# Four-head graph attention encoder and decoder with MLPs, norms, neighbour averaging

A Trainium2 kernel in raw Bass, and a series of changes to it. Each change is traced through the code, then its result is given.

Eight passes each take one pair of heads and one chunk of 2048 columns, and run over 32 row tiles in cycles of eight, with four slots in `ering`, `mask_w` and `vx`. SP brings masks and stored tiles, ScalarE makes the exponentials of scaled tanh, VectorE multiplies them by the mask, and TensorE accumulates them in PSUM against weights that Pool prepares in `vx`. In the first four passes the tiles in `KEPT` are also written to `e_d` as fp16 high and low parts, and the last four passes load them again instead of computing them. Between the two halves an encoder MLP with batch norm runs in place on `agg`, and a decoder, layer norm and a neighbour average follow at the end. All order between engines comes from counted semaphores, with thresholds computed by helpers such as `made`, `kept` and `halves`.

## The inputs

The reference program's inputs, by name, type and shape:

~~~text
x: float32 [4096, 256]
adj: float32 [4096, 4096]
L0_gnn_W: float32 [4, 64, 64]
L0_gnn_V: float32 [4, 2, 64, 1]
L0_gnn_enc_bn_gamma: float32 [256]
L0_gnn_enc_bn_beta: float32 [256]
L0_gnn_enc_mlp_W: float32 [256, 256]
L0_gnn_enc_mlp_b: float32 [256]
L0_gnn_enc_mlp_bn_gamma: float32 [256]
L0_gnn_enc_mlp_bn_beta: float32 [256]
L0_gnn_dec_mlp_W: float32 [256, 256]
L0_gnn_dec_mlp_b: float32 [256]
L0_gnn_dec_mlp_bn_gamma: float32 [256]
L0_gnn_dec_mlp_bn_beta: float32 [256]
~~~

## The kernel

This version passes the check below. Parts that the changes do not touch are left out, as marked.

~~~python
from contextlib import ExitStack
import concourse.bass as bass
from concourse import mybir
ALU = mybir.AluOpType
ACT = mybir.ActivationFunctionType
F32 = mybir.dt.float32
F16 = mybir.dt.float16
F8 = mybir.dt.float8e4
ds = bass.ds
P = 128
N = 4096
F = 256
H = 4
D = F // H
NT = N // P
NB = F // P
HP = 2
CH = 2048
NCH = N // CH
BK = 512
NC = N // BK
PASSES = NCH * NB
RING = 4
CYCLE = 8
ITS = NT // CYCLE
EPS_BN = 1e-6
EPS_LN = 1e-5
EPS_NORM = 1e-12
TINY = 1e-30
SCALE = 2048.0
KEPT = [0, 3, 6]
SPLIT = [2, 5]
MADE = [u for u in range(CYCLE) if u not in KEPT]
ALL = list(range(CYCLE))
GI = 512
NG = N // GI
GT = GI // P
def build(nc, xT, x, adjT, W, WT, V, enc_g, enc_b, encm_WT, encm_bias, encm_g, encm_b,
          decm_WT, decm_bias, decm_g, decm_b, out):
    adj8 = nc.dram_tensor("adj8", [N, N // 4], F32, kind="Internal").ap()
    f1_d = nc.dram_tensor("f1_d", [H, N], F32, kind="Internal").ap()
    e_d = nc.dram_tensor("e_d", [PASSES * ITS * len(KEPT) * P, 2 * HP * CH], F16, kind="Internal").ap()
    den_d = nc.dram_tensor("den_d", [H, N], F32, kind="Internal").ap()
    rec_d = nc.dram_tensor("rec_d", [H, N], F32, kind="Internal").ap()
    with ExitStack() as ctx:
        def sb(name, shape, dt=F32):
            return ctx.enter_context(nc.sbuf_tensor(name, shape, dt))
        def sem(name):
            return ctx.enter_context(nc.semaphore(name))
        vals = sb("vals", [P, NT, F])
# ... lines 51 to 76 left out
        ps = ctx.enter_context(nc.psum_tensor("ps", [P, 8, BK], F32))
# ... lines 78 to 113 left out
        out_free = [sem(f"out_free{k}") for k in range(GT)]
        def first_visit(p):
            return p in (0, NB)
        def visit(p):
            return sum(first_visit(q) for q in range(p))
        def reload(p):
            return p - visit(p)
        def chunk(p):
            return (p % PASSES) // NB
        def pair(p):
            return p % NB
        def tile_of(it, u):
            return it * CYCLE + u
        def first_it(it):
            return isinstance(it, int) and it == 0
        def very_first(p, it, u):
            return p == 0 and first_it(it) and u < RING
        def computed(p):
            return ALL if p < PASSES else MADE
        def in_slot(p, u):
            return [v for v in computed(p) if v % RING == u % RING]
        def made(p, it, u):
            if p < PASSES:
                return NT * p + tile_of(it, u) + 1
            return NT * PASSES + len(MADE) * (ITS * (p - PASSES) + it) + MADE.index(u) + 1
        def kept(p, it, u):
            return len(KEPT) * (ITS * (p % PASSES) + it) + KEPT.index(u) + 1
        def splits(p, it, u):
            return len(SPLIT) * (ITS * (p - PASSES) + it) + SPLIT.index(u) + 1
        def loads(p, it, u):
            if p < PASSES:
                return reload(p) * NT // RING + it * CYCLE // RING + u // RING + 1
            us = in_slot(p, u)
            return reload(PASSES) * NT // RING + len(us) * (ITS * (p - PASSES) + it) + us.index(u) + 1
        def loaded(p, it, u):
            us = [v for v in KEPT if v % RING == u % RING]
            return len(us) * (ITS * (p - PASSES) + it) + us.index(u) + 1
        def before(p, it, u, us=None):
            mine = us(p, u) if us else [u % RING, u % RING + RING]
            if mine.index(u):
                return p, it, mine[mine.index(u) - 1]
            if first_it(it):
                return p - 1, ITS - 1, (us(p - 1, u) if us else mine)[-1]
            return p, it - 1, mine[-1]
        def halves(tiles, h=HP - 1):
            return HP * (tiles - 1) + h + 1
        def hi_lo(p):
            if p < PASSES - 1:
                return agg[:, 0, CH:N].bitcast(F16), agg[:, 1, CH:N].bitcast(F16)
            return stage[:, 0, :].bitcast(F16), stage[:, 1, :].bitcast(F16)
        def evacuations(p):
            return 4 * (p + 1) if p < PASSES else 4 * PASSES + 2 * (p + 1 - PASSES)
        def held(eng):
            eng.sem_inc(s["held"], 1)
        block = ctx.enter_context(nc.Block())
        @block.sync
        def _(sp):
# ... lines 171 to 176 left out
                    sp.dma_start(vbd[rows, b, H + h:H + h + 1], V[h, 1]).then_inc(s["w_in"], 16)
                    sp.dma_start(wm[rows, b, c:c + D], W[h]).then_inc(s["w_in"], 16)
                for k in range(4):
                    c = slice(k * N // 4, (k + 1) * N // 4)
                    sp.dma_start(xTs[:, :, c], xT.rearrange("(b p) n -> p b n", p=P)[:, :, c]).then_inc(x_in[k], 16)
                for k, v in enumerate((enc_g, enc_b, encm_bias, encm_g, encm_b, decm_bias, decm_g, decm_b)):
                    sp.dma_start(cols[:, :, k], v.rearrange("(b p) -> p b", p=P)).then_inc(s["cols_in"], 16)
            sp.dma_start(wenc[:, :, :], encm_WT.rearrange("(b p) o -> p b o", p=P)).then_inc(s["mlp_in"], 16)
            sp.dma_start(wdec[:, :, :], decm_WT.rearrange("(b p) o -> p b o", p=P)).then_inc(s["mlp_in"], 16)
            def store_f1(c):
                sp.wait_ge(s["f1_copied"], (c + 1) * NC // NCH)
                sp.dma_start(f1_d[:, c * CH:(c + 1) * CH], f1row[:, c * CH:(c + 1) * CH])\
                    .then_inc(s["f1_stored"], 16)
                sp.wait_ge(s["f1_stored"], 16 * (c + 1))
            def load_f1(p):
                for h in range(HP):
                    src = f1_d[pair(p) * HP + h:pair(p) * HP + h + 1, chunk(p) * CH:(chunk(p) + 1) * CH]
                    sp.dma_start(f1b[:, p % 2, h, :], src.to_broadcast([P, CH])).then_inc(f1_in[p % 2], 16)
            store_f1(0)
            load_f1(0)
            load_f1(1)
            def bring_adj(p, it, us=ALL):
                for u in us:
                    n = tile_of(it, u)
                    k = visit(p) * NT + n
                    if not (very_first(p, it, u) and u < 2):
                        sp.wait_ge(s["mask_conv"], k - 1)
                    sp.dma_start(stage[:, u % 2, :], adjT[ds(n * P, P), chunk(p) * CH:(chunk(p) + 1) * CH])\
                        .then_inc(stage_in[u % 2], 16)
                    if u > 0:
                        store_adj8(p, it, u - 1)
                    if very_first(p, it, u) and u == 1:
                        store_f1(1)
                    if u - 2 in KEPT:
                        store_e(p, it, u - 2)
                    if u == CYCLE - 1:
                        store_adj8(p, it, u)
                        if u - 1 in KEPT:
                            store_e(p, it, u - 1)
            def store_adj8(p, it, u):
                n = tile_of(it, u)
                sp.wait_ge(s["mask_conv"], visit(p) * NT + n + 1)
                sp.dma_start(adj8[ds(n * P, P), chunk(p) * CH // 4:(chunk(p) + 1) * CH // 4],
                             mask_w[:, u % RING, :]).then_inc(adj_stored[u % RING], 16)
            def load_masks(p, it, us=ALL):
                for u in us:
                    n = tile_of(it, u)
                    if u in computed(p):
                        sp.wait_ge(s["p_ready"], halves(made(*before(p, it, u, in_slot))))
                        sp.dma_start(mask_w[:, u % RING, :], adj8[ds(n * P, P), chunk(p) * CH // 4:(chunk(p) + 1) * CH // 4])\
                            .then_inc(mask_in[u % RING], 16)
                    else:
                        load_e(p, it, u)
                    if p < PASSES:
                        if u - RING in KEPT:
                            store_e(p, it, u - RING)
                        if u == CYCLE - 1:
                            for v in KEPT:
                                if v >= RING:
                                    store_e(p, it, v)
            def store_e(p, it, u):
                k = kept(p, it, u)
                for a, (made_it, stored) in enumerate((("hi_split", "hi_stored"), ("lo_split", "lo_stored"))):
                    sp.wait_ge(s[made_it], k)
                    sp.dma_start(e_d[ds((k - 1) * P, P), a * HP * CH:(a + 1) * HP * CH], hi_lo(p)[a])\
                        .then_inc(s[stored], 16)
            def load_e(p, it, u):
                sp.wait_ge(s["e_used"], halves(NT * p + tile_of(it, u) - RING + 1))
                sp.dma_start(ering16[:, u % RING, :], e_d[ds((kept(p, it, u) - 1) * P, P), :])\
                    .then_inc(e_loaded[u % RING], 16)
            def spread_den(p):
                sp.wait_ge(s["evacuated"], evacuations(p))
                for h in range(HP):
                    sp.dma_start(den_d[pair(p) * HP + h:pair(p) * HP + h + 1, chunk(p) * CH:(chunk(p) + 1) * CH],
                                 rden[D * h:D * h + 1, :]).then_inc(s["den_stored"], 16)
                sp.wait_ge(s["den_stored"], 32 * (p + 1))
                for h in range(HP):
                    src = den_d[pair(p) * HP + h, chunk(p) * CH:(chunk(p) + 1) * CH]
                    sp.dma_start(dsm[D * h:D * h + D, :], src.rearrange("(q c) -> q c", c=32))\
                        .then_inc(s["den_in"], 16)
            def spread_rec(p):
                sp.wait_ge(s["rec_made"], 2 * (p + 1))
                for h in range(HP):
                    dst = rec_d[pair(p) * HP + h, chunk(p) * CH:(chunk(p) + 1) * CH]
                    sp.dma_start(dst.rearrange("(q c) -> q c", c=32), rsm[D * h:D * h + D, :])\
                        .then_inc(s["rec_stored"], 16)
                sp.wait_ge(s["rec_stored"], 32 * (p + 1))
                load_rec(p)
            def load_rec(p):
                for h in range(HP):
                    src = rec_d[pair(p) * HP + h:pair(p) * HP + h + 1, chunk(p) * CH:(chunk(p) + 1) * CH]
                    sp.dma_start(rden[D * h:D * h + D, :], src.to_broadcast([D, CH])).then_inc(s["rden_in"], 16)
            for p in range(2 * PASSES):
                tiles = bring_adj if first_visit(p) else load_masks
                if p == 1:
                    for k in range(RING):
                        sp.wait_ge(adj_stored[k], 16 * NT // RING)
                if p == NB + 1:
                    for k in range(RING):
                        sp.wait_ge(adj_stored[k], 32 * NT // RING)
                if p == PASSES:
                    tiles(p, 0, (1, 2))
                    for stored in ("hi_stored", "lo_stored"):
                        sp.wait_ge(s[stored], 16 * kept(p - 1, ITS - 1, KEPT[-1]))
                tiles(p, 0, (0, 3) if p == PASSES else ALL[:RING])
                if 1 <= p <= PASSES:
                    spread_den(p - 1)
                if p == PASSES:
                    spread_rec(p - 1)
                tiles(p, 0, ALL[RING:])
                if p > PASSES:
                    sp.wait_ge(s["agg_done"], p - 1)
                    load_rec(p - 1)
                if 1 <= p < PASSES:
                    spread_rec(p - 1)
                if 1 <= p and p + 1 < 2 * PASSES:
                    sp.wait_ge(s["tanh_done"], halves(made(p - 1, ITS - 1, CYCLE - 1)))
                    load_f1(p + 1)
                with sp.Fori(1, ITS) as it:
                    tiles(p, it)
            sp.wait_ge(s["agg_done"], 2 * PASSES - 1)
            load_rec(2 * PASSES - 1)
            sp.wait_ge(s["e_used"], halves(2 * PASSES * NT))
            sp.dma_start(xn, x.rearrange("(t p) f -> p t f", p=P)).then_inc(s["xn_in"], 16)
            sp.wait_ge(s["agg_done"], 2 * PASSES)
            adj_v = adj8.rearrange("(t p) n -> p t n", p=P)
            def load_group(g, slot):
                sp.dma_start(adjg_w[:, slot, :, :], adj_v[:, :, ds(g * (GI // 4), GI // 4)]).then_inc(adjg_in[slot], 16)
            def store_group(g):
                for k in range(GT):
                    sp.wait_ge(s["y_ready"], GT * g + k + 1)
                    sp.dma_start(out[ds(g * GI + k * P, P), :], ybuf[:, k, :]).then_inc(out_free[k], 16)
            load_group(0, 0)
            load_group(1, 1)
# ... lines 311 to 320 left out
        def _(pool):
# ... lines 322 to 326 left out
            pool.affine_select(out=ident[:, :], in_=ident[:, :], compare_op=ALU.not_equal, fill=1.0,
                               base=0, pattern=[[-1, P]], channel_multiplier=1).then_inc(s["ident_set"], 1)
            pool.memset(vx[:, :, :, :], 1.0).then_inc(s["ones_set"], 1)
            pool.memset(ones16[:, :], 1.0).then_inc(s["ones_set"], 1)
# ... lines 331 to 333 left out
            def steps(p, it):
                for u in ALL:
                    n = tile_of(it, u)
                    if not very_first(p, it, u):
                        pool.wait_ge(s["e_used"], halves(NT * p + n - RING + 1))
                    v = vals[:, ds(n, 1), pair(p) * P:(pair(p) + 1) * P].rearrange("p a c -> p (a c)")
                    w, w16 = vx[:, u % RING, :, :], vx16[:, u % RING, :]
# ... lines 341 to 343 left out
                    elif u in KEPT + SPLIT:
# ... lines 345 to 356 left out
                        pool.tensor_scalar(w16[:, D:3 * D], vd[:, :], SCALE, None, ALU.mult)\
                            .then_inc(s["vx_ready"], 1)
                    else:
                        pool.tensor_copy(w[:, 0, 0:D], v[:, 0:D])
                        pool.tensor_copy(w[:, 1, D:P], v[:, D:P]).then_inc(s["vx_ready"], 1)
            for p in range(2 * PASSES):
                if p == 0:
                    pool.wait_ge(s["xw_free"], NT)
                if p == PASSES:
                    pool.wait_ge(s["e_used"], halves(NT * PASSES))
                    pool.memset(vx[:, :, :, :], 0.0).then_inc(s["vx_zero"], 1)
                    pool.wait_ge(s["vx_zero"], 1)
                    pool.wait_ge(s["tr_copied"], NT // 2)
                steps(p, 0)
                with pool.Fori(1, ITS) as it:
                    steps(p, it)
        @block.scalar
        def _(act):
            def slot_free(p, it, u, h):
                if very_first(p, it, u):
                    if u < 2:
                        act.wait_ge(s["xw_free"], u + 1)
                    else:
                        act.wait_ge(s["xw_free"], NT)
                        act.wait_ge(s["f1_copied"], NC)
                    return
                q, jt, v = before(p, it, u)
                if q >= PASSES and v in SPLIT:
                    act.wait_ge(s["split_done"], halves(splits(q, jt, v), h))
                    return
                if q >= PASSES and v in KEPT:
                    h = HP - 1
                act.wait_ge(s["e_used"], halves(NT * q + tile_of(jt, v) + 1, h))
                if q < PASSES and v in KEPT:
                    act.wait_ge(s["lo_split"], kept(q, jt, v))
            def steps(p, it, us=ALL):
                for u in us:
                    if u in computed(p):
                        for h in range(HP):
                            k = pair(p) * HP + h
                            slot_free(p, it, u, h)
                            act.activation(ering[:, u % RING, h * CH:(h + 1) * CH], f1b[:, p % 2, h, :], ACT.Tanh,
                                           bias=f2h[:, ds(tile_of(it, u), 1), k], scale=0.5)\
                                .then_inc(s["tanh_done"], 1)
                        for h in range(HP):
                            e = ering[:, u % RING, h * CH:(h + 1) * CH]
                            act.wait_ge(s["tanh_done"], halves(made(p, it, u), h))
                            act.activation(e, e, ACT.Exp, scale=0.5).then_inc(s["e_ready"], 1)
            def elu_parts(k, v, full, free, room, bank, tmp, slot, bias):
                act.wait_ge(s[full], k + 1)
                if isinstance(k, int) and k == 0:
                    for stored in ("hi_stored", "lo_stored"):
                        act.wait_ge(s[stored], 16 * kept(PASSES - 1, ITS - 1, KEPT[-1]))
                if not (isinstance(k, int) and k < 4):
                    act.wait_ge(s[room], k - 3)
                b = cols[:, v % 2, bias:bias + 1] if bias is not None else 0.0
                act.activation(tmp[:, 0, slot + v, :], ps[:, bank + v, :], ACT.Exp, bias=b)
                act.activation(tmp[:, 1, slot + v, :], ps[:, bank + v, :], ACT.Relu, bias=b).then_inc(s[free], 1)
            def bn_sqrt(k):
                act.wait_ge(s["bn_mv"], k + 1)
                act.activation(bnc[:, k, :, 0], mv[:, :, 1], ACT.Sqrt, bias=eps[:, 0:1]).then_inc(s["bn_sd"], 1)
            def encoder():
                def piece(c, v):
                    for o in range(NB):
                        elu_parts(2 * c + o, 2 * v + o, "z_full", "z_free", "h_ready", 0, tmp_enc, 0, 2)
                for c in range(2):
                    piece(c, c)
                with act.Fori(1, NC // 2) as i:
                    for v in range(2):
                        piece(2 * i + v, v)
                bn_sqrt(1)
                with act.Fori(0, 2) as i:
                    for v in range(NC):
                        act.wait_ge(s["tr_full"], NC * i + v + 1)
                        act.activation(vals[:, ds(2 * (NC * i + v), 2), :].rearrange("p a f -> p (a f)"),
                                       ps[:, v, :], ACT.Copy).then_inc(s["tr_copied"], 1)
            def decoder():
                def y_piece(c, v):
                    for o in range(NB):
                        elu_parts(2 * c + o, 2 * v + o, "y_full", "y_free", "yc_ready", 4, tmp_dec, 4, None)
                def z_piece(c, v):
                    for o in range(NB):
                        elu_parts(2 * NC + 2 * c + o, 2 * v + o, "z_full", "z_free", "h_ready", 0, tmp_dec, 0, 5)
# ... lines 440 to 450 left out
            def affine_out(c):
                for b in range(NB):
                    a = agg[:, b, c * BK:(c + 1) * BK]
                    act.activation(a, a, ACT.Identity, scale=bnc[:, 2, b, 1:2], bias=bnc[:, 2, b, 3:4])\
                        .then_inc(s["emb_ready"], 1)
            def ln_sqrt(g):
                act.wait_ge(s["ln_aggr"], 8 * (g + 1))
                act.activation(lnsd[:, 8 * g:8 * g + 8, 0], lnmv[:, 8 * g:8 * g + 8, 1], ACT.Sqrt,
                               bias=eps[:, 1:2]).then_inc(s["ln_sd"], 1)
            def hi(g):
                act.wait_ge(s["x1_done"], 8 * (g + 1))
                act.activation(x1s[:, 8 * g:8 * g + 8, 0:F], vals[:, 8 * g:8 * g + 8, :], ACT.Copy)\
                    .then_inc(s["hi_made"], 1)
            def lo(g):
                act.wait_ge(s["d_made"], g + 1)
                act.activation(x1s[:, 8 * g:8 * g + 8, F:2 * F], dtmp[:, 8 * (g % 2):8 * (g % 2) + 8, :],
                               ACT.Copy, scale=SCALE).then_inc(s["lo_made"], 1)
# ... lines 468 to 509 left out
        def _(dve):
# ... lines 511 to 513 left out
            def f1_rows(c):
                for u in range(4):
                    dve.wait_ge(s["f1_full"], 4 * c + u + 1)
                    dve.tensor_copy(agg[0:H, 0, (4 * c + u) * BK:(4 * c + u + 1) * BK], ps[0:H, u, :])\
                        .then_inc(s["f1_copied"], 1)
# ... lines 519 to 530 left out
            f1_rows(1)
            def masks(p, it, us=ALL):
                for u in us:
                    if u not in computed(p):
                        continue
                    n = tile_of(it, u)
                    slot = u % RING
                    if first_visit(p):
                        dve.wait_ge(stage_in[u % 2], 16 * (visit(p) * NT // 2 + it * CYCLE // 2 + u // 2 + 1))
                        if not very_first(p, it, u):
                            dve.wait_ge(adj_stored[slot], 16 * (visit(p) * NT // RING + it * CYCLE // RING + u // RING))
                        held(dve)
                        dve.tensor_copy(mask[:, slot, :], stage[:, u % 2, :], saturate=False)\
                            .then_inc(s["mask_conv"], 1)
                        dve.wait_ge(s["mask_conv"], visit(p) * NT + n + 1)
                    else:
                        dve.wait_ge(mask_in[slot], 16 * loads(p, it, u))
                    for h in range(HP):
                        e = ering[:, slot, h * CH:(h + 1) * CH]
                        dve.wait_ge(s["e_ready"], halves(made(p, it, u), h))
                        held(dve)
                        if p < PASSES:
                            dve.tensor_tensor(e, e, mask[:, slot, :], ALU.mult).then_inc(s["p_ready"], 1)
                        else:
                            dve.scalar_tensor_tensor(out=e, in0=e, scalar=SCALE, in1=mask[:, slot, :],
                                                     op0=ALU.mult, op1=ALU.mult).then_inc(s["p_ready"], 1)
                    if p < PASSES and u in KEPT:
                        keep(p, it, u)
                    if p >= PASSES and u in SPLIT and not (p == PASSES and first_it(it) and u < RING):
                        split(p, it, u)
            def keep(p, it, u):
# ... lines 562 to 568 left out
                else:
                    dve.wait_ge(s["hi_stored"], 16 * (k - 1))
                dve.wait_ge(s["p_ready"], halves(made(p, it, u)))
                dve.tensor_scalar(hi, e, SCALE, None, ALU.mult).then_inc(s["hi_split"], 1)
                if not first:
                    dve.wait_ge(s["lo_stored"], 16 * (k - 1))
# ... lines 575 to 577 left out
            def split(p, it, u):
# ... lines 579 to 582 left out
                for h, (e, hi, lo) in enumerate(parts):
                    dve.wait_ge(s["p_ready"], halves(made(p, it, u), h))
                    if q >= PASSES:
                        dve.wait_ge(s["e_used"], halves(NT * q + tile_of(jt, v) + 1, h))
                    dve.tensor_copy(hi, e).then_inc(s["split_step"], 1)
                for h, (e, hi, lo) in enumerate(parts):
                    dve.wait_ge(s["split_step"], halves(k, h))
                    dve.tensor_tensor(lo, e, hi, ALU.subtract).then_inc(s["split_done"], 1)
            def evacuate(p):
                if p == PASSES - 2:
                    for stored in ("hi_stored", "lo_stored"):
                        dve.wait_ge(s[stored], 16 * kept(p, ITS - 1, KEPT[-1]))
                for h in range(HP):
                    dve.wait_ge(s["e_used"], halves(NT * (p + 1), h))
                    rows = slice(D * h, D * h + D)
                    a = agg[rows, pair(p), chunk(p) * CH:(chunk(p) + 1) * CH].rearrange("p (k n) -> p k n", k=4)
                    banks = slice(4 * h, 4 * h + 4)
                    if p < PASSES:
                        dve.tensor_copy(a, ps[0:D, banks, :]).then_inc(s["evacuated"], 1)
                        dve.tensor_copy(rden[D * h:D * h + 1, :].rearrange("p (k n) -> p k n", k=4),
                                        ps[D:D + 1, banks, :]).then_inc(s["evacuated"], 1)
                    else:
                        k = HP * (p - PASSES) + h + 1
                        dve.tensor_scalar(a, ps[D * (1 - h):D * (1 - h) + D, banks, :], 1.0 / SCALE, None, ALU.mult)\
                            .then_inc(s["u_step"], 1)
                        dve.wait_ge(s["u_step"], k)
                        dve.tensor_tensor(a, ps[rows, banks, :], a, ALU.add).then_inc(s["evacuated"], 1)
            def reciprocals(p):
                dve.wait_ge(s["den_in"], 32 * (p + 1))
                dve.tensor_scalar(dsm[:, :], dsm[:, :], TINY, None, ALU.max).then_inc(s["rec_made"], 1)
                dve.wait_ge(s["rec_made"], 2 * p + 1)
                dve.reciprocal(rsm[:, :], dsm[:, :]).then_inc(s["rec_made"], 1)
            def normalise(p):
                dve.wait_ge(s["rden_in"], 32 * (p + 1))
                dve.wait_ge(s["evacuated"], evacuations(p))
                a = agg[:, pair(p), chunk(p) * CH:(chunk(p) + 1) * CH]
                if p < PASSES:
                    dve.tensor_tensor(a, a, rden[:, :], ALU.mult).then_inc(s["agg_done"], 1)
                    dve.wait_ge(s["agg_done"], p + 1)
                    for k in range(4):
                        c = chunk(p) * 4 + k
                        last = dve.bn_stats(stats[:, pair(p), c, :], agg[:, pair(p), c * BK:(c + 1) * BK])
                    return last
                dve.scalar_tensor_tensor(out=a, in0=a, scalar=1.0 / SCALE, in1=rden[:, :], op0=ALU.mult,
                                         op1=ALU.mult).then_inc(s["agg_done"], 1)
            step = [0]
            def link(ins):
                step[0] += 1
                ins.then_inc(s["bn_step"], 1)
                dve.wait_ge(s["bn_step"], step[0])
            def bn_coefficients(k, gamma, beta):
                for b in range(NB):
                    last = dve.bn_aggr(mv[:, b, :], stats[:, b, :, :].rearrange("p c s -> p (c s)"))
                last.then_inc(s["bn_mv"], 1)
                dve.wait_ge(s["bn_mv"], k + 1)
                dve.wait_ge(s["bn_sd"], k + 1)
                c = bnc[:, k, :, :]
                link(dve.reciprocal(c[:, :, 1], c[:, :, 0]))
                link(dve.tensor_tensor(c[:, :, 1], c[:, :, 1], cols[:, :, gamma], ALU.mult))
                link(dve.tensor_tensor(c[:, :, 2], mv[:, :, 0], c[:, :, 1], ALU.mult))
                link(dve.tensor_tensor(c[:, :, 3], cols[:, :, beta], c[:, :, 2], ALU.subtract))
            def h_piece(base, c, v, tmp, src, dst):
                for o in range(NB):
                    k, slot = base + 2 * c + o, 2 * v + o
                    cc = ds(c * BK, BK)
                    e, r = tmp[:, 0, slot, :], tmp[:, 1, slot, :]
                    dve.wait_ge(s["z_free"], k + 1)
                    dve.scalar_tensor_tensor(out=r, in0=e, scalar=1.0, in1=r, op0=ALU.min, op1=ALU.add)\
                        .then_inc(s["elu_step"], 1)
                    dve.wait_ge(s["z_full"], base + 2 * c + 2)
                    dve.wait_ge(s["elu_step"], 2 * k + 1)
                    dve.scalar_tensor_tensor(out=dst[:, o, cc], in0=r, scalar=-1.0, in1=src[:, o, cc],
                                             op0=ALU.add, op1=ALU.add).then_inc(s["elu_step"], 1)
                    dve.wait_ge(s["elu_step"], 2 * k + 2)
                    dve.bn_stats(stats[:, o, ds(c, 1), :], dst[:, o, cc]).then_inc(s["h_ready"], 1)
            def yc_piece(c, v):
                for o in range(NB):
                    k, slot = 2 * c + o, 4 + 2 * v + o
                    e, r = tmp_dec[:, 0, slot, :], tmp_dec[:, 1, slot, :]
                    dve.wait_ge(s["y_free"], k + 1)
                    dve.scalar_tensor_tensor(out=r, in0=e, scalar=1.0, in1=r, op0=ALU.min, op1=ALU.add)\
                        .then_inc(s["y_step0"], 1)
                    dve.wait_ge(s["y_step0"], k + 1)
                    dve.tensor_scalar(yc[:, o, ds(c * BK, BK)], r, -1.0, None, ALU.add).then_inc(s["yc_ready"], 1)
            def encoder():
                bn_coefficients(0, 0, 1)
                for cc in (slice(0, BK), slice(BK, N)):
                    for b in range(NB):
                        dve.tensor_scalar(agg[:, b, cc], agg[:, b, cc], bnc[:, 0, b, 1:2], bnc[:, 0, b, 3:4],
                                          ALU.mult, ALU.add).then_inc(s["xn_ready"], 1)
                dve.wait_ge(s["xn_ready"], 2 * NB)
                with dve.Fori(0, NC // 2) as i:
                    for v in range(2):
                        h_piece(0, 2 * i + v, v, tmp_enc, agg, agg)
                dve.wait_ge(s["h_ready"], 2 * NC)
                bn_coefficients(1, 3, 4)
                for c in range(NC):
                    for b in range(NB):
                        a = agg[:, b, c * BK:(c + 1) * BK]
                        dve.tensor_scalar(a, a, bnc[:, 1, b, 1:2], bnc[:, 1, b, 3:4], ALU.mult, ALU.add)\
                            .then_inc(s["em_ready"], 1)
            for p in range(2 * PASSES):
                if p == PASSES:
                    evacuate(p - 1)
                    masks(p, 0, (0, 1))
                    reciprocals(p - 1)
                    masks(p, 0, (2, 3))
                    normalise(p - 1).then_inc(s["stats_done"], 1)
                    dve.wait_ge(s["stats_done"], 1)
                    dve.wait_ge(s["cols_in"], 16 * 8)
                    encoder()
                    for u in SPLIT:
                        if u < RING:
                            split(p, 0, u)
                else:
                    masks(p, 0, (0,))
                    if p:
                        evacuate(p - 1)
                    masks(p, 0, (1, 2, 3))
                masks(p, 0, (4, 5, 6, 7))
                if 1 <= p < PASSES:
                    reciprocals(p - 1)
                masks(p, 1)
                if p >= 1 and p != PASSES:
                    normalise(p - 1)
                with dve.Fori(2, ITS) as it:
                    masks(p, it)
            evacuate(2 * PASSES - 1)
            normalise(2 * PASSES - 1)
            yc_piece(0, 0)
            with dve.Fori(0, NC // 2 - 1) as i:
                for v in range(2):
                    yc_piece(2 * i + v + 1, (v + 1) % 2)
                    h_piece(2 * NC, 2 * i + v, v, tmp_dec, yc, agg)
            yc_piece(NC - 1, 1)
            h_piece(2 * NC, NC - 2, 0, tmp_dec, yc, agg)
            h_piece(2 * NC, NC - 1, 1, tmp_dec, yc, agg)
            dve.wait_ge(s["h_ready"], 4 * NC)
            bn_coefficients(2, 6, 7)
            def sums(g):
                def tile_stats(j):
                    dve.wait_ge(s["sum_ready"], j + 1)
                    for t in range(2 * j, 2 * j + 2):
                        last = dve.bn_stats(lnst[:, t, :], vals[:, t, :])
                    return last
                for j in range(4 * g, 4 * g + 4):
                    dve.wait_ge(s["tr_full"], NT // 2 + j + 1)
                    dve.tensor_tensor(vals[:, 2 * j:2 * j + 2, :].rearrange("p a f -> p (a f)"), ps[:, j % 8, :],
                                      xn[:, 2 * j:2 * j + 2, :].rearrange("p a f -> p (a f)"), ALU.add)\
                        .then_inc(s["sum_ready"], 1)
                    if j > 4 * g:
# ... lines 734 to 737 left out
            def norm(g):
                dve.wait_ge(s["ln_sd"], g + 1)
                t8 = slice(8 * g, 8 * g + 8)
                dve.reciprocal(lnsd[:, t8, 1], lnsd[:, t8, 0]).then_inc(s["ln_rec"], 1)
                dve.wait_ge(s["ln_rec"], g + 1)
                dve.wait_ge(s["ln_aggr"], 8 * (g + 1))
                for t in range(8 * g, 8 * g + 8):
                    dve.tensor_scalar(vals[:, t, :], vals[:, t, :], lnmv[:, t, 0:1], lnsd[:, t, 1:2],
                                      ALU.subtract, ALU.mult).then_inc(s["x1_done"], 1)
            def rest(g):
                t8 = slice(8 * g, 8 * g + 8)
                dve.wait_ge(s["hi_made"], g + 1)
                if g >= 2:
                    dve.wait_ge(s["lo_made"], g - 1)
                dve.tensor_tensor(dtmp[:, 8 * (g % 2):8 * (g % 2) + 8, :], vals[:, t8, :], x1s[:, t8, 0:F],
                                  ALU.subtract).then_inc(s["d_made"], 1)
# ... lines 754 to 769 left out
            with dve.Fori(0, NG) as g:
                for k in range(GT):
# ... lines 772 to 777 left out
                    dve.tensor_copy(d[:, 1:2], ps[:, 4 + k, 0:1]).then_inc(s["u_free"], 1)
                    dve.tensor_scalar(d[:, 2:3], d[:, 0:1], EPS_NORM, None, ALU.max).then_inc(s["deg_step"], 1)
                    dve.wait_ge(s["deg_step"], 7 * r + 2)
                    dve.reciprocal(d[:, 3:4], d[:, 2:3]).then_inc(s["deg_step"], 1)
                    dve.wait_ge(s["deg_step"], 7 * r + 3)
                    dve.tensor_scalar(d[:, 4:5], d[:, 3:4], 1.0, None, ALU.add).then_inc(s["deg_step"], 1)
                    dve.wait_ge(s["deg_step"], 7 * r + 4)
                    dve.wait_ge(s["u_free"], GT + r + 1)
# ... lines 786 to 791 left out
                    dve.scalar_tensor_tensor(out=utmp[:, k, :], in0=utmp[:, k, :], scalar=d[:, 6:7],
                                             in1=vals[:, ds(r, 1), :].rearrange("p a f -> p (a f)"),
                                             op0=ALU.mult, op1=ALU.add).then_inc(s["y_step"], 1)
                    dve.wait_ge(s["y_step"], 3 * r + 1)
                    dve.bn_stats(lnst[:, k, :], utmp[:, k, :]).then_inc(s["y_step"], 1)
# ... lines 797 to 806 left out
        def _(pe):
# ... lines 808 to 813 left out
            def f1_rows(c):
                if c >= 4:
                    pe.wait_ge(s["f1_copied"], c - 3)
                if c % 2 == 0:
                    pe.wait_ge(x_in[c // 2], 16)
                for b in range(NB):
                    last = pe.matmul(ps[0:H, c % 4, :], wm[:, b, P:P + H], xTs[:, b, c * BK:(c + 1) * BK],
                                     start=(b == 0), stop=(b == NB - 1))
                last.then_inc(s["f1_full"], 1)
# ... lines 823 to 837 left out
            def steps(p, it):
                for u in ALL:
# ... lines 840 to 843 left out
                    if u not in computed(p):
                        pe.wait_ge(e_loaded[slot], 16 * loaded(p, it, u))
                    for h in range(HP):
                        if p >= PASSES and u in SPLIT:
                            pe.wait_ge(s["split_done"], halves(splits(p, it, u), h))
                        elif u in computed(p):
                            pe.wait_ge(s["p_ready"], halves(made(p, it, u), h))
                        if start and p % PASSES:
                            before_it = evacuations(p - 1) - evacuations(p - 2) if p > 1 else 4
# ... lines 853 to 868 left out
                        last.then_inc(s["e_used"], 1)
            def z_chunk(w, src, c, base):
                for o in range(NB):
                    k = base + 2 * c + o
                    if k >= 4:
                        pe.wait_ge(s["z_free"], k - 3)
                    for b in range(NB):
                        last = pe.matmul(ps[:, k % 4, :], w[:, b, o * P:(o + 1) * P],
                                         src[:, b, c * BK:(c + 1) * BK], start=(b == 0), stop=(b == NB - 1))
                    last.then_inc(s["z_full"], 1)
            def transposes(c, bank):
                for q in range(2):
                    for t in range(2):
                        for b in range(NB):
                            n = 4 * c + 2 * q + t
                            last = pe.transpose(ps[:, bank + q, t * F + b * P:t * F + (b + 1) * P],
                                                agg[:, b, n * P:(n + 1) * P], ident[:, :])
                    last.then_inc(s["tr_full"], 1)
            for p in range(2 * PASSES):
                if p == PASSES:
# ... lines 889 to 891 left out
                    for c in range(NC):
                        pe.wait_ge(s["xn_ready"], NB if c == 0 else 2 * NB)
                        z_chunk(wenc, agg, c, 0)
                    pe.wait_ge(s["z_free"], 2 * NC)
                    for c in range(NC):
                        pe.wait_ge(s["em_ready"], 2 * c + 2)
# ... lines 898 to 905 left out
            def y_chunk(c):
                pe.wait_ge(s["agg_done"], 2 * PASSES if c >= NC // NCH else 2 * PASSES - NB)
                for o in range(NB):
                    k = 2 * c + o
                    if k >= 4:
                        pe.wait_ge(s["y_free"], k - 3)
                    pe.matmul(ps[:, 4 + k % 4, :], wtbd[:, o, :], agg[:, o, c * BK:(c + 1) * BK],
                              start=True, stop=True).then_inc(s["y_full"], 1)
# ... lines 914 to 916 left out
            for c in range(NC):
                pe.wait_ge(s["yc_ready"], 2 * c + 2)
                z_chunk(wdec, yc, c, 2 * NC)
                if c + 2 < NC:
                    y_chunk(c + 2)
            pe.wait_ge(s["z_free"], 4 * NC)
            pe.wait_ge(s["y_free"], 2 * NC)
            for c in range(NC):
                pe.wait_ge(s["emb_ready"], 2 * c + 2)
# ... lines 926 to 942 left out
def kernel(x, adj, L0_gnn_W, L0_gnn_V, L0_gnn_enc_bn_gamma, L0_gnn_enc_bn_beta, L0_gnn_enc_mlp_W,
# ... lines 944 to 959 left out
    for name, a in host.items():
        a = np.ascontiguousarray(a)
        arrays[f"in_{name}"] = a
        args.append(nc.dram_tensor(f"in_{name}", a.shape, mybir.dt.from_np(a.dtype), kind="ExternalInput").ap())
    out = nc.dram_tensor("out", [N, F], F32, kind="ExternalOutput").ap()
# ... lines 965 to 968 left out
~~~

## The check

Each version is built for the chip and then run in the instruction-level simulator with its race detector on. The run must end, and the outputs must be finite and agree with the reference within bounds. A version can fail by a data race (a PSUM bank conflict among them), a semaphore race, a deadlock, NaN or inf, wrong values, a read of memory that it has not written, or a refusal by the build. The simulator fills memory that was never written with NaN and refuses most reads of bytes that still belong to an earlier tile.

## Change 1, to the kernel above

~~~diff
--- before.py
+++ after.py
@@ -205,8 +205,6 @@
                         .then_inc(stage_in[u % 2], 16)
                     if u > 0:
                         store_adj8(p, it, u - 1)
-                    if very_first(p, it, u) and u == 1:
-                        store_f1(1)
                     if u - 2 in KEPT:
                         store_e(p, it, u - 2)
                     if u == CYCLE - 1:
@@ -284,6 +282,8 @@
                 if p == PASSES:
                     spread_rec(p - 1)
                 tiles(p, 0, ALL[RING:])
+                if p == 0:
+                    store_f1(1)
                 if p > PASSES:
                     sp.wait_ge(s["agg_done"], p - 1)
                     load_rec(p - 1)
@@ -384,8 +384,6 @@
                 if q >= PASSES and v in SPLIT:
                     act.wait_ge(s["split_done"], halves(splits(q, jt, v), h))
                     return
-                if q >= PASSES and v in KEPT:
-                    h = HP - 1
                 act.wait_ge(s["e_used"], halves(NT * q + tile_of(jt, v) + 1, h))
                 if q < PASSES and v in KEPT:
                     act.wait_ge(s["lo_split"], kept(q, jt, v))
~~~

The change moves `store_f1(1)` behind the first eight tiles of pass 0, and lets `slot_free` wait for head `h` alone where a kept tile held the slot. Two things are to be checked: whether the second chunk of `f1row` can be stored before `keep` needs its bytes in `agg`, and whether half `h` of a loaded `ering` slot is read by no matmul after head `h`.

`f1_rows` copies into `agg[0:H, 0, ...]` and counts `f1_copied`; chunk 1 lies in columns 2048 to 4095. `hi_lo(0)` returns `agg[:, 0, CH:N]`, which covers those bytes, so `keep` of tile 0 must hold its `hi` until `store_f1(1)` is done. SP now reaches that store only after tile 7. At `u` = 2 it calls `store_adj8(p, it, u - 1)`, which waits for `mask_conv` 2. The vector engine runs `keep` of tile 0 before it converts tile 1, so `mask_conv` stays at 1. `keep` needs the store, the store needs SP past tile 1's mask, and that mask needs `keep` over. ScalarE stops in `slot_free` of tile 4 on `lo_split` 1, and TensorE on tile 1's `p_ready`.

A loaded slot holds 8192 fp16 values, `hi` of both heads in the first 8192 bytes. Half 0 of `ering` is 2048 fp32 words, those very bytes, so a Tanh after head 0 alone overwrites head 1's `hi`. That second fault needs `q >= PASSES`; pass 0 already stands still.

Verdict: it deadlocks.

Result: the version deadlocked.

~~~text
DeadlockException: Deadlock detected!
simulate(): machine quiescent with 41 timeline(s) still parked — deadlock:
  core 0 I-10674: parked on DeviceAcquire { device: Engine { engine: PE, component: WAIT_STAGE }, role: OTHER, parts: DeviceParts { mask: 65535, mode: 0 } }
  core 0 I-10674: parked on SemWait { wait: SyncWait { sync_type: semaphore, id: 115, ant_name: Some("p_ready"), wait_mode: sem_ge_imm, wait_value: Some(3), wait_reg: None }, receive_overhead_ns: 29 }
  core 0 I-10675: parked on DeviceAcquire { device: Engine { engine: PE, component: WAIT_STAGE }, role: OTHER, parts: DeviceParts { mask: 65535, mode: 0 } }
  core 0 I-10676: parked on DeviceAcquire { device: Engine { engine: PE, component: WAIT_STAGE }, role: OTHER, parts: DeviceParts { mask: 65535, mode: 0 } }
[cut]
~~~

## Change 2, to the kernel above

~~~diff
--- before.py
+++ after.py
@@ -275,10 +275,9 @@
                     for k in range(RING):
                         sp.wait_ge(adj_stored[k], 32 * NT // RING)
                 if p == PASSES:
-                    tiles(p, 0, (1, 2))
                     for stored in ("hi_stored", "lo_stored"):
                         sp.wait_ge(s[stored], 16 * kept(p - 1, ITS - 1, KEPT[-1]))
-                tiles(p, 0, (0, 3) if p == PASSES else ALL[:RING])
+                tiles(p, 0, ALL[:RING])
                 if 1 <= p <= PASSES:
                     spread_den(p - 1)
                 if p == PASSES:
~~~

At `p == PASSES` the change makes SP wait for `hi_stored` and `lo_stored` first, and then bring tiles 0 to 3 in order. Two things are to be checked: whether these waits can be met before any mask of that pass is loaded, and whether the loads into `mask_w` and `ering16`, in their new order, each find their slot free and reach the engines that wait for them.

`kept(p - 1, ITS - 1, KEPT[-1])` is 3 * 15 + 3 = 48, so both waits ask for 768. SP issues the 48th pair of stores in pass 3's last cycle, at `u == CYCLE - 1`, after waiting for `hi_split` and `lo_split` 48. `keep` raises these in pass 3, from masks that SP has already loaded. Only the ends of issued transfers remain, so no mask of pass 4 is needed.

Tiles 0 and 3 go through `load_e`, which waits for `e_used` `halves(125)` = 250 and `halves(128)` = 256. Tiles 1 and 2 wait for `p_ready` 252 and 254. Pass 3 ends with both counts at 256, and tiles 28 to 31 were the last users of slots 0 to 3, so each slot is free.

The arrivals count on separate semaphores: `e_loaded[0]` and `e_loaded[3]` to 16, `mask_in[1]` and `mask_in[2]` to 16 * 17, so their order among themselves does not matter. `masks(p, 0, (0, 1))` skips tile 0 and of these arrivals needs only `mask_in[1]`. `reciprocals(p - 1)` needs `spread_den`, which SP reaches after waits that pass 3 alone fulfils.

Verdict: it passes the check.

Result: the version passed the check.

## Change 3, to the kernel above

~~~diff
--- before.py
+++ after.py
@@ -699,9 +699,10 @@
                     if p:
                         evacuate(p - 1)
                     masks(p, 0, (1, 2, 3))
-                masks(p, 0, (4, 5, 6, 7))
+                masks(p, 0, (4,))
                 if 1 <= p < PASSES:
                     reciprocals(p - 1)
+                masks(p, 0, (5, 6, 7))
                 masks(p, 1)
                 if p >= 1 and p != PASSES:
                     normalise(p - 1)
~~~

The change moves `reciprocals(p - 1)` on the vector engine from after tile 7 of a pass's first cycle to after tile 4. Two things are to be checked: whether SP can bring `den_in` to `32 * p` without anything the vector engine does after tile 4, and whether the DMAs of the previous pass have finished with `rsm` when `reciprocals` writes it at the new place.

At the new place `reciprocals(p - 1)` runs for `p` = 1 to 3 and waits for `den_in` 32 * `p`. SP raises it in `spread_den(p - 1)`, issued after tiles 0 to 3. That call waits for `evacuated` 4 * `p`, and `evacuate(p - 1)` stands right behind tile 0 on the vector engine. For `p` = 1 and 3 those four loads wait for `p_ready` of the pass before. For `p` = 2 they need `mask_conv` 35 and `store_e` of tile 0, work on tiles 0 to 2. SP brings tile 4 behind `spread_den`, so the `den_in` transfers are issued before tile 4 arrives, and nothing from tile 5 on feeds them.

`rsm` was last read by the stores of `spread_rec(p - 2)` in pass `p - 1`. SP awaits `rec_stored` 32 * (`p` - 1) and only then issues `load_rec`, which brings `rden_in` to 32 * (`p` - 1). `normalise(p - 2)` waits for that count within pass `p - 1`. The vector engine therefore enters pass `p` with `rsm` free, wherever in it the write stands; at `p` = 1 there is no earlier reader.

Verdict: it passes the check.

Result: the version passed the check.
